# A change to a kernel

A Trainium2 kernel in raw Bass. Each change is traced through the code before it is run; then its result is given, and at the end why.

## The inputs

From the reference program:

~~~python
kernel_name = 'mk_adj_preln_d1_adj_r2_df2ebb'
_drawn_inputs = setup_inputs
def setup_inputs(seed: int=0):
    np.random.seed(seed)
    _w = jnp.asarray
    def _rec_inputs():
        import jax
        import jax.numpy as jnp
        _gk = jax.random.key(seed)
        x = -0.0001538 + 1 * jax.random.normal(jax.random.fold_in(_gk, 1), (32, 256, 384), jnp.float32)
        _a = jax.random.bernoulli(jax.random.fold_in(_gk, 2), 0.0625, (32, 256, 256))
        _a = jnp.logical_or(_a, jnp.eye(256, dtype=bool))
        adj = _a
        return (x, adj)
    x, adj = _rec_inputs()
    def _L0_gnn_setup():
        import jax, jax.numpy as jnp
        import numpy as np
        B, S, H = (4, 1024, 384)
        NUM_HEADS = 6
        HEAD_SIZE = H // NUM_HEADS
        NEG = -9000000000000000.0
        def _heads(x):
            b, s, _ = x.shape
            return x.reshape(b, s, NUM_HEADS, HEAD_SIZE).transpose(0, 2, 1, 3)
        key = jax.random.key(seed)
        ks = jax.random.split(key, 10)
        seq_inputs = jax.random.normal(ks[0], (B, S, H), dtype=jnp.float32)
        gm = jax.random.randint(ks[1], (B, S, S), 0, 2) > 0
        graph_mask = gm | jnp.eye(S, dtype=bool)[None]
        sc = 1.0 / np.sqrt(H)
        Wq = jax.random.normal(ks[2], (H, H), dtype=jnp.float32) * sc
        bq = jnp.zeros((H,), dtype=jnp.float32)
        Wk = jax.random.normal(ks[3], (H, H), dtype=jnp.float32) * sc
        bk = jnp.zeros((H,), dtype=jnp.float32)
        Wv = jax.random.normal(ks[4], (H, H), dtype=jnp.float32) * sc
        bv = jnp.zeros((H,), dtype=jnp.float32)
        Wf = jax.random.normal(ks[5], (H, H), dtype=jnp.float32) * sc
        bf = jnp.zeros((H,), dtype=jnp.float32)
        return {'seq_inputs': seq_inputs, 'Wq': Wq, 'bq': bq, 'Wk': Wk, 'bk': bk, 'Wv': Wv, 'bv': bv, 'Wf': Wf, 'bf': bf, 'graph_mask': graph_mask}
    _L0_gnn_all = _L0_gnn_setup()
    _L0_gnn_in = {k: v for k, v in _L0_gnn_all.items() if k in ('Wq', 'bq', 'Wk', 'bk', 'Wv', 'bv', 'Wf', 'bf')}
    del _L0_gnn_all
    return {'x': x, 'adj': adj, 'L0_gnn_Wq': _L0_gnn_in['Wq'], 'L0_gnn_bq': _L0_gnn_in['bq'], 'L0_gnn_Wk': _L0_gnn_in['Wk'], 'L0_gnn_bk': _L0_gnn_in['bk'], 'L0_gnn_Wv': _L0_gnn_in['Wv'], 'L0_gnn_bv': _L0_gnn_in['bv'], 'L0_gnn_Wf': _L0_gnn_in['Wf'], 'L0_gnn_bf': _L0_gnn_in['bf']}
def setup_inputs(seed=0):
    import zlib
    import numpy as np
    out = dict(_drawn_inputs(seed))
    spreads = {'L0_gnn_bq': (0.0, 0.8),
     'L0_gnn_bk': (0.0, 0.8),
     'L0_gnn_bv': (0.0, 0.1),
     'L0_gnn_bf': (0.0, 0.1)}
    factors = {}
    for name, (base, spread) in spreads.items():
        noise = np.random.default_rng([zlib.crc32(name.encode()), seed]).standard_normal(out[name].shape)
        drawn = base * np.exp(spread * noise) if base else spread * noise
        out[name] = jnp.asarray(drawn.astype(out[name].dtype))
    for name, factor in factors.items():
        out[name] = (out[name] * factor).astype(out[name].dtype)
    return out
~~~

## The kernel

This version passes the check below. Parts that the changes do not touch are left out, as marked.

~~~python
import math
from contextlib import ExitStack
import concourse.bass as bass
from concourse import mybir
F32 = mybir.dt.float32
F16 = mybir.dt.float16
I32 = mybir.dt.int32
ALU = mybir.AluOpType
ACT = mybir.ActivationFunctionType
AX_X = mybir.AxisListType.X
P = 128
HEADS = 6
EPS = 1e-5
NEG = -9000000000000000.0
H_SCALE = 2.0 ** 10
P_SCALE = 2.0 ** 14
P_RAISE = math.log(P_SCALE)
TOP = 2.0 ** 14
LEAST = 2.0 ** -60
LEAST_QK = 2.0 ** -10
W_COL = (0, 1, 4)
EXPONENT = 0x7F800000
WARM_UPS = 22
WARM_UPS_MORE = 14
FAR = 3.0e38
RING = 4
def gnn_attention(nc, x, adj, Wq, bq, Wk, bk, Wv, bv, Wf, bf, out):
    B, S, H = x.shape
    D = H // HEADS
    C = H // P
    QT = S // P
    V1 = D + 1
    UNITS = QT * C
    GROUPS = UNITS // 2
    LAG = 4
    assert D * 2 == P and QT == 2 and C == 3 and B % 2 == 0
    ctx = ExitStack()
    with ctx:
        def sb(name, shape, dt):
            return ctx.enter_context(nc.sbuf_tensor(name, shape, dt))
        def bank(name):
            return ctx.enter_context(nc.psum_tensor(name, [P, 512], F32))
        def sem(name):
            return ctx.enter_context(nc.semaphore(name))
# ... lines 45 to 72 left out
        adj_in = [sb(f"adj_in{p}", [P, QT, S], adj.dtype) for p in range(2)]
        residual = [sb(f"residual{p}", [P, QT, H], F32) for p in range(RING)]
        mask = [sb(f"mask{p}", [P, QT, S], F32) for p in range(2)]
        stats = sb("stats", [P, QT, 6], F32)
        mean_var = sb("mean_var", [P, QT, 2], F32)
        var_s = sb("var_s", [P, QT], F32)
        neg_mean = sb("neg_mean", [P, QT], F32)
        rstd = sb("rstd", [P, QT], F32)
        normed = sb("normed", [P, QT, H], F32)
        h_hi = [sb(f"h_hi{p}", [P, C, S], F16) for p in range(2)]
        h_lo = [sb(f"h_lo{p}", [P, C, S], F16) for p in range(2)]
        qk32 = [sb(f"qk32_{j}", [P, 2, S], F32) for j in range(C)]
        split = [[sb(f"split{p}_{j}", [P, 4, S], F16) for j in range(C)] for p in range(2)]
        v_hi = [sb(f"v_hi{p}", [P, QT, HEADS, V1], F16) for p in range(2)]
        v_lo = [sb(f"v_lo{p}", [P, QT, HEADS, D], F16) for p in range(2)]
        logits = [sb(f"logits{u}", [P, 2, S], F32) for u in range(3)]
        least = [sb(f"least{u}", [P, 2], F32) for u in range(3)]
        raised = [sb(f"raised{u}", [P, 2], F32) for u in range(3)]
        probs = [sb(f"probs{u}", [P, 2, S], F32) for u in range(3)]
        p_rows = [sb(f"p_rows{u}", [P, 2, 2, S], F16) for u in range(UNITS)]
        p_cols = [sb(f"p_cols{u}", [P, 2, 2, QT, P], F16) for u in range(UNITS)]
        inv_sum = [sb(f"inv_sum{t}", [P, HEADS], F32) for t in range(QT)]
        context = [sb(f"context{t}", [P, HEADS, D], F32) for t in range(QT)]
        ct_hi = [sb(f"ct_hi{t}", [P, C, P], F16) for t in range(QT)]
        ct_lo = [sb(f"ct_lo{t}", [P, C, P], F16) for t in range(QT)]
        result = [sb(f"result{t}", [P, H], F32) for t in range(QT)]
        score_bank = [bank("scores0"), bank("scores1")]
# ... lines 100 to 102 left out
        R_HT = ring[0:2]
        R_QK = [ring[0], ring[3], ring[2]]
        R_V = [ring[3], ring[2]]
        R_CT = [ring[1], ring[0]]
        R_OUT = [ring[1], ring[3]]
# ... lines 108 to 129 left out
        moments = sem("moments")
        var_ready = sem("var_ready")
        rstd_ready = sem("rstd_ready")
        norm_ready = sem("norm_ready")
        mask_ready = sem("mask_ready")
        residual_ready = sem("residual_ready")
        ht_ready = sem("ht_ready")
        h_hi_ready = sem("h_hi_ready")
        h_lo_ready = sem("h_lo_ready")
        qk_ready = sem("qk_ready")
        qk32_ready = sem("qk32_ready")
        qk_hi_ready = sem("qk_hi_ready")
        qk_lo_ready = sem("qk_lo_ready")
        v_ready = sem("v_ready")
        v_hi_ready = sem("v_hi_ready")
        v_lo_ready = sem("v_lo_ready")
        scores_ready = sem("scores_ready")
        logits_ready = sem("logits_ready")
        probs_ready = sem("probs_ready")
# ... lines 149 to 159 left out
        ct_lo_ready = sem("ct_lo_ready")
        out_ready = sem("out_ready")
        result_ready = sem("result_ready")
        class Batch:
            def __init__(self, k):
                self.k, self.parity, self.slot = k, k % 2, k % RING
            def __add__(self, n):
                return Batch(self.k + n)
            def exists(self):
                return 0 <= self.k < B
            def count(self, per, extra=0):
                return self.k * per + extra
            def dma_count(self, buffers):
                return (self.k // buffers + 1) * 16
        def wait(eng, s, value):
            if value > 0:
                eng.wait_ge(s, value)
        LAST, PREV = Batch(B - 1), Batch(B - 2)
        last_pt = {4: ring[2], 5: score_bank[0]}
        UP_TO, FROM = slice(0, 2), slice(2, 3)
        def ctx_of(b, t):
            bank = peak_bank if b.k == B - 1 and t == 0 else ctx_bank
            return bank[:, 0:HEADS * V1].rearrange("p (h d) -> p h d", h=HEADS)
        def pair(j):
            return slice(j * P, (j + 1) * P)
        def w_scale(n):
            return f_scale[:, 0:1] if n == 3 else qkv_scale[:, W_COL[n]:W_COL[n] + 1]
        def cycles(cycle):
            for k in range(1, B - 1):
                cycle(Batch(k))
        x_v = x.rearrange("b (t p) h -> b p t h", p=P)
        adj_v = adj.rearrange("b (t p) k -> b p t k", p=P)
        out_v = out.rearrange("b (t p) h -> b t p h", p=P)
        block = ctx.enter_context(nc.Block())
        @block.sync
        def _(sp):
            def load_x(b):
                sp.dma_start(x_in[b.slot][:], x_v[b.k]).then_inc(x_loaded[b.slot], 16)
            def load_adj(b):
                sp.dma_start(adj_in[b.parity][:], adj_v[b.k]).then_inc(adj_loaded[b.parity], 16)
            def store(b, t):
                wait(sp, result_ready, b.count(2, t + 1))
                sp.dma_start(out_v[b.k, t], result[t][:]).then_inc(out_stored[t], 16)
            def transpose_probs(b, u):
                wait(sp, p_lo_ready, b.count(UNITS, u + 1))
                sp.dma_start_transpose(p_cols[u][:].rearrange("p w a s q -> p (w a s) q"),
                                       p_rows[u][:].rearrange("p w a k -> p (w a k)")).then_inc(p_placed[u], 16)
            def load_w(n, W):
                sp.dma_start(w_raw[:, n], W.rearrange("(c p) n -> p c n", p=P)).then_inc(w_in[n], 16)
            def load_w_in_two(n, W, c):
                rows = W.rearrange("(c p) n -> p c n", p=P)
                sp.dma_start(w_raw[:, n, 0:c], rows[:, 0:c]).then_inc(w_in[n], 16)
                sp.dma_start(w_raw[:, n, c:C], rows[:, c:C]).then_inc(w_tail_in, 16)
            load_x(Batch(0))
            load_w(0, Wq)
            load_w_in_two(1, Wk, 2)
            load_w(2, Wv)
# ... lines 217 to 220 left out
            load_adj(Batch(1))
            sp.wait_ge(mask_ready, 2)
            load_adj(Batch(2))
            def cycle(b):
                here, before, front = b.exists(), (b + -1).exists(), (b + 1).exists()
                if before:
                    transpose_probs(b + -1, 4)
                if (b + -2).exists():
                    store(b + -2, 0)
                if before:
                    transpose_probs(b + -1, 5)
                if here:
                    transpose_probs(b, 0)
                if (b + -2).exists():
                    store(b + -2, 1)
                if here and (b + 4).exists():
                    wait(sp, residual_ready, b.count(2, 2))
                    load_x(b + 4)
                if here:
                    transpose_probs(b, 1)
                if here:
                    transpose_probs(b, 2)
                if (b + 3).exists() and front:
                    wait(sp, mask_ready, (b + 1).count(2, 2))
                    load_adj(b + 3)
                if here:
                    transpose_probs(b, 3)
            transpose_probs(Batch(0), 0)
            sp.wait_ge(residual_ready, 2)
            load_x(Batch(4))
            transpose_probs(Batch(0), 1)
            transpose_probs(Batch(0), 2)
            sp.wait_ge(mask_ready, 4)
            load_adj(Batch(3))
            transpose_probs(Batch(0), 3)
            cycles(cycle)
            def store_last(t):
                sp.wait_ge(result_ready, LAST.count(2, t + 1))
                sp.dma_start(out_v[LAST.k, t], normed[:, t]).then_inc(out_stored[t], 16)
            transpose_probs(PREV, 4)
            store(PREV + -1, 0)
            transpose_probs(PREV, 5)
            transpose_probs(LAST, 0)
            store(PREV + -1, 1)
            for u in (1, 2, 3):
# ... lines 266 to 269 left out
            store_last(1)
            for t in range(QT):
                sp.wait_ge(out_stored[t], 16 * (B + 1))
        @block.gpsimd
        def _(pool):
            def normalise(b):
                wait(pool, var_ready, b.count(2, 2))
                pool.tensor_tensor(rstd[:], var_s[:], half[:], ALU.pow).then_inc(rstd_ready, 1)
                pool.wait_ge(rstd_ready, b.count(1, 1))
                wait(pool, ht_ready, b.count(2, 0))
                for t in range(QT):
                    pool.tensor_scalar(normed[:, t], x_in[b.slot][:, t], neg_mean[:, t:t + 1],
                                       rstd[:, t:t + 1], ALU.add, ALU.mult).then_inc(norm_ready, 1)
            def make_mask(b):
                wait(pool, adj_loaded[b.parity], b.dma_count(2))
                wait(pool, logits_ready, (b + -1).count(2 * UNITS, 0))
                for t in range(QT):
                    pool.tensor_scalar(mask[b.parity][:, t], adj_in[b.parity][:, t], -1.0,
                                       mask_scale[:, 0:1], ALU.add, ALU.mult).then_inc(mask_ready, 1)
            def split_lo(b, j):
                wait(pool, qk_hi_ready, b.count(C, j + 1))
                pool.tensor_tensor(split[b.parity][j][:, 0:4:3, :], qk32[j][:], split[b.parity][j][:, 1:3, :],
                                   ALU.subtract).then_inc(qk_lo_ready, 1)
            def add_bias(b):
                wait(pool, x_loaded[b.slot], b.dma_count(RING))
                if (b + -RING).exists():
                    wait(pool, result_ready, (b + -RING).count(2, 2))
                for t in range(QT):
                    pool.tensor_tensor(residual[b.slot][:, t], x_in[b.slot][:, t], bf_full[:],
                                       ALU.add).then_inc(residual_ready, 1)
            def probs_lo(b, u):
                wait(pool, p_hi_ready, b.count(UNITS, u + 1))
                pool.tensor_tensor(p_rows[u][:, 1], probs[u % 3][:], p_rows[u][:, 0],
                                   ALU.subtract).then_inc(p_lo_ready, 1)
            pool.memset(ident[:], 0.0).then_inc(pool_const, 1)
            pool.memset(half[:], -0.5).then_inc(pool_const, 1)
# ... lines 306 to 310 left out
            def chained(count):
                pool.wait_ge(pool_chain, count)
# ... lines 313 to 349 left out
            def cycle(b):
                here, before, front = b.exists(), (b + -1).exists(), (b + 1).exists()
                if before:
                    probs_lo(b + -1, 5)
                if (b + 2).exists():
                    normalise(b + 2)
                if here:
                    probs_lo(b, 0)
                if front:
                    make_mask(b + 1)
                if here:
                    probs_lo(b, 1)
                if front:
                    split_lo(b + 1, 0)
                if here:
                    probs_lo(b, 2)
                if front:
                    split_lo(b + 1, 1)
                if here:
                    probs_lo(b, 3)
                if front:
                    add_bias(b + 1)
                if here:
                    probs_lo(b, 4)
                if front:
                    split_lo(b + 1, 2)
# ... lines 376 to 382 left out
        def _(act):
            def exps(b, u):
                wait(act, p_lo_ready, b.count(UNITS, u - 2))
                wait(act, raised_ready, b.count(UNITS, u + 1))
                for a in range(2):
                    act.activation(probs[u % 3][:, a], logits[u % 3][:, a], ACT.Exp,
                                   bias=raised[u % 3][:, a:a + 1], scale=-1.0).then_inc(probs_ready, 1)
            def probs_hi(b, u):
                wait(act, probs_ready, b.count(2 * UNITS, 2 * u + 2))
                act.activation(p_rows[u][:, 0], probs[u % 3][:], ACT.Copy).then_inc(p_hi_ready, 1)
            def h_hi_part(b):
                for n, (c0, c1, src) in enumerate(((0, 2, R_HT[0]), (2, 3, R_HT[1]))):
                    wait(act, ht_ready, b.count(2, n + 1))
                    act.activation(h_hi[b.parity][:, c0:c1].rearrange("p c s -> p (c s)"),
                                   src[:, 0:(c1 - c0) * S], ACT.Relu).then_inc(h_hi_ready, 1)
            def qk_full(b, j):
                wait(act, qk_ready, b.count(C, j + 1))
                for n in range(2):
                    act.activation(qk32[j][:, n], R_QK[j][:, n * S:(n + 1) * S], ACT.Identity,
                                   bias=qk_bias_s[:, n, j:j + 1], scale=qkv_ratio[:, n:n + 1])\
                       .then_inc(qk32_ready, 1)
            def v_hi_part(b, t):
                wait(act, v_ready, b.count(2, t + 1))
                act.activation(v_hi[b.parity][:, t, :, 0:D], R_V[t][:, 0:H].rearrange("p (h d) -> p h d", d=D),
                               ACT.Copy, scale=qkv_ratio[:, 2:3]).then_inc(v_hi_ready, 1)
            def context_hi(b, t):
                wait(act, ct_ready, b.count(2, t + 1))
                act.activation(ct_hi[t][:].rearrange("p c q -> p (c q)"), R_CT[t][:, 0:H],
                               ACT.Copy).then_inc(ct_hi_ready, 1)
            def weights_hi(n, cols=slice(0, H)):
                act.activation(w_hi[:, n, :, cols], w_raw[:, n, :, cols], ACT.Copy,
                               scale=w_scale(n)).then_inc(w_hi_ready, 1)
            def load_column(dst, src):
                act.dma_start(dst, src.rearrange("(c p) -> p c", p=P),
                              allow_slow_non_contiguous=True).then_inc(small_in, 16)
# ... lines 418 to 441 left out
            act.activation(bf_full[:], ctx_bank[:, 0:H], ACT.Copy).then_inc(bf_ready, 1)
            h_hi_part(Batch(1))
            exps(Batch(0), 0)
            probs_hi(Batch(0), 0)
            v_hi_part(Batch(0), 0)
            exps(Batch(0), 1)
            v_hi_part(Batch(0), 1)
            probs_hi(Batch(0), 1)
            qk_full(Batch(1), 0)
            exps(Batch(0), 2)
            probs_hi(Batch(0), 2)
            qk_full(Batch(1), 1)
            exps(Batch(0), 3)
            probs_hi(Batch(0), 3)
            qk_full(Batch(1), 2)
            exps(Batch(0), 4)
            probs_hi(Batch(0), 4)
            exps(Batch(0), 5)
            probs_hi(Batch(0), 5)
            v_hi_part(Batch(1), 0)
            act.wait_ge(scales_ready, 3)
            weights_hi(3)
            def cycle(b):
                here, before, front = b.exists(), (b + -1).exists(), (b + 1).exists()
                if front:
                    h_hi_part(b + 1)
                if here:
                    exps(b, 0)
                    probs_hi(b, 0)
                if here:
                    v_hi_part(b, 1)
                    exps(b, 1)
                    probs_hi(b, 1)
                if front:
                    qk_full(b + 1, 0)
                if before:
                    context_hi(b + -1, 0)
                if here:
                    exps(b, 2)
                    probs_hi(b, 2)
                if front:
                    qk_full(b + 1, 1)
                if here:
                    exps(b, 3)
                    probs_hi(b, 3)
                if front:
                    qk_full(b + 1, 2)
                if here:
                    exps(b, 4)
                    probs_hi(b, 4)
                if before:
                    context_hi(b + -1, 1)
                if here:
                    exps(b, 5)
                    probs_hi(b, 5)
                if front:
                    v_hi_part(b + 1, 0)
            cycles(cycle)
            def turned_hi(u, nth):
                act.wait_ge(pt_ready, nth)
                act.activation(p_cols[u][:, 0].rearrange("p a s q -> p (a s q)"), last_pt[u][:],
                               ACT.Copy).then_inc(pt_hi_ready, 1)
            def context_hi_last(chunks, nth):
                act.wait_ge(ct_ready, LAST.count(2, nth))
                act.activation(ct_hi[1][:, chunks].rearrange("p c q -> p (c q)"),
                               R_CT[1][:, chunks.start * P:chunks.stop * P], ACT.Copy).then_inc(ct_hi_ready, 1)
# ... lines 508 to 526 left out
        def _(dve):
            chain = [0]
            def step(*instructions):
                for i in instructions:
                    i.then_inc(dve_chain, 1)
                chain[0] += len(instructions)
                dve.wait_ge(dve_chain, chain[0])
            def mask_and_max(b, u):
                t, j = u // C, u % C
                wait(dve, scores_ready, b.count(GROUPS, u // 2 + 1))
                if u == 0:
                    wait(dve, mask_ready, b.count(2, 2))
                wait(dve, probs_ready, b.count(2 * UNITS, 2 * u - 4))
                for a in range(2):
                    dve.tensor_tensor_reduce(
                        out=logits[u % 3][:, a], in0=score_bank[a][:, u % 2 * S:(u % 2 + 1) * S],
                        in1=mask[b.parity][:, t], scale=logit_unscale[:, 0:1], scalar=FAR,
                        op0=ALU.add, op1=ALU.min, accum_out=least[u % 3][:, a:a + 1]).then_inc(logits_ready, 1)
                dve.wait_ge(logits_ready, b.count(2 * UNITS, 2 * u + 2))
                dve.tensor_scalar(raised[u % 3][:], least[u % 3][:], P_RAISE, None, ALU.add).then_inc(raised_ready, 1)
            def h_lo_part(b):
                for n, (c0, c1, src) in enumerate(((0, 2, R_HT[0]), (2, 3, R_HT[1]))):
                    wait(dve, h_hi_ready, b.count(2, n + 1))
                    dve.scalar_tensor_tensor(
                        out=h_lo[b.parity][:, c0:c1].rearrange("p c s -> p (c s)"), in0=src[:, 0:(c1 - c0) * S],
                        scalar=0.0, in1=h_hi[b.parity][:, c0:c1].rearrange("p c s -> p (c s)"),
                        op0=ALU.max, op1=ALU.subtract).then_inc(h_lo_ready, 1)
            def qk_hi_part(b, j):
                wait(dve, qk32_ready, b.count(2 * C, 2 * j + 2))
                dve.tensor_copy(split[b.parity][j][:, 1:3], qk32[j][:]).then_inc(qk_hi_ready, 1)
            def v_lo_part(b, t):
                wait(dve, v_hi_ready, b.count(2, t + 1))
                dve.scalar_tensor_tensor(
                    out=v_lo[b.parity][:, t], in0=R_V[t][:, 0:H].rearrange("p (h d) -> p h d", d=D),
                    scalar=qkv_ratio[:, 2:3], in1=v_hi[b.parity][:, t, :, 0:D],
                    op0=ALU.mult, op1=ALU.subtract).then_inc(v_lo_ready, 1)
            def divide(b, t):
                wait(dve, ctx_ready, b.count(UNITS, C * (t + 1)))
                ctx_ps = ctx_of(b, t)
                dve.reciprocal(inv_sum[t][:], ctx_ps[:, :, D]).then_inc(inv_ready, 1)
                dve.wait_ge(inv_ready, b.count(2, t + 1))
                dve.tensor_tensor(context[t][:], ctx_ps[:, :, 0:D],
                                  inv_sum[t][:].unsqueeze(2).to_broadcast([P, HEADS, D]),
                                  ALU.mult).then_inc(context_ready, 1)
            def context_lo(b, t):
                wait(dve, ct_hi_ready, b.count(2, t + 1))
                dve.tensor_tensor(ct_lo[t][:].rearrange("p c q -> p (c q)"), R_CT[t][:, 0:H],
                                  ct_hi[t][:].rearrange("p c q -> p (c q)"),
                                  ALU.subtract).then_inc(ct_lo_ready, 1)
            def finish(b, t):
                wait(dve, out_ready, b.count(2, t + 1))
                wait(dve, residual_ready, b.count(2, t + 1))
                wait(dve, out_stored[t], b.count(16, 16))
                dve.scalar_tensor_tensor(out=result[t][:], in0=R_OUT[t][:, 0:H], scalar=out_unscale[:, 0:1],
                                         in1=residual[b.slot][:, t], op0=ALU.mult,
                                         op1=ALU.add).then_inc(result_ready, 1)
            def layer_stats(b, parts):
                if 0 in parts:
                    wait(dve, x_loaded[b.slot], b.dma_count(RING))
                for t in parts:
                    dve.bn_stats(out=stats[:, t], in_=x_in[b.slot][:, t]).then_inc(moments, 1)
            def layer_moments(b):
                for t in range(QT):
                    dve.wait_ge(moments, b.count(4, t + 1))
                    dve.bn_aggr(out=mean_var[:, t], in_=stats[:, t]).then_inc(moments, 1)
                dve.wait_ge(moments, b.count(4, 4))
                wait(dve, norm_ready, b.count(2, 0))
                dve.tensor_scalar(var_s[:], mean_var[:, :, 1], EPS, H_SCALE ** -2, ALU.add,
                                  ALU.mult).then_inc(var_ready, 1)
                dve.tensor_scalar(neg_mean[:], mean_var[:, :, 0], -1.0, None,
                                  ALU.mult).then_inc(var_ready, 1)
            def weight_peak(n, out, c0=0, c1=C):
                return dve.tensor_reduce(out, w_raw[:, n, c0:c1].rearrange("p c n -> p (c n)"), AX_X, ALU.max,
                                         apply_absolute_value=True)
            def powers(cols, bounds, scales, unscales, nth):
                step(dve.tensor_scalar(bounds[:, cols].bitcast(I32), bounds[:, cols].bitcast(I32), EXPONENT, None,
                                       ALU.bitwise_and))
                step(dve.tensor_scalar(unscales[:, cols], bounds[:, cols], 1.0 / TOP, None, ALU.mult))
                dve.reciprocal(scales[:, cols], unscales[:, cols]).then_inc(scales_ready, 1)
                dve.wait_ge(scales_ready, nth)
            def join_peaks(spread, cols, nth):
                dve.wait_ge(peaks_spread, nth)
                n = cols.stop - cols.start
                dve.tensor_reduce(peak_all[:, cols], spread[:, 0:n * P].rearrange("p (n q) -> p n q", n=n), AX_X,
                                  ALU.max).then_inc(peaks_joined, 1)
                dve.wait_ge(peaks_joined, nth)
            def weights_lo(n, nth, cols=slice(0, H)):
                dve.wait_ge(w_hi_ready, nth)
                dve.scalar_tensor_tensor(
                    out=w_lo[:, n, :, cols], in0=w_raw[:, n, :, cols], scalar=w_scale(n),
                    in1=w_hi[:, n, :, cols], op0=ALU.mult, op1=ALU.subtract).then_inc(w_lo_ready, 1)
            for t in range(QT):
                dve.sem_inc(out_stored[t], 16)
# ... lines 620 to 633 left out
            step(weight_peak(1, peak_tail[:], 2, 3))
            dve.tensor_tensor(peak[:, 1:2], peak[:, 1:2], peak_tail[:], ALU.max).then_inc(peak_ready, 1)
            join_peaks(peak_bank, slice(0, 4), 1)
            step(dve.tensor_scalar(qkv_bound[:, 0:2], peak_all[:, 0:2], LEAST, None, ALU.max),
# ... lines 638 to 660 left out
            def scale_output():
                join_peaks(peak_bank, slice(5, 6), 3)
                step(dve.tensor_scalar(f_bound[:], peak_all[:, 5:6], LEAST, None, ALU.max))
                powers(slice(0, 1), f_bound, f_scale, f_unscale, 3)
                step(dve.tensor_tensor(out_unscale[:], qkv_unscale[:, 5:6], f_unscale[:], ALU.mult))
# ... lines 666 to 674 left out
            layer_moments(Batch(2))
            mask_and_max(Batch(0), 3)
            qk_hi_part(Batch(1), 0)
            scale_output()
            mask_and_max(Batch(0), 4)
            qk_hi_part(Batch(1), 1)
            layer_stats(Batch(3), (0,))
            qk_hi_part(Batch(1), 2)
            mask_and_max(Batch(0), 5)
            layer_stats(Batch(3), (1,))
            layer_moments(Batch(3))
            def cycle(b):
                here, before, front = b.exists(), (b + -1).exists(), (b + 1).exists()
                if here:
                    mask_and_max(b, 0)
                if before:
                    divide(b + -1, 0)
                if front:
                    h_lo_part(b + 1)
                if here:
                    mask_and_max(b, 1)
                if here:
                    v_lo_part(b, 0)
                    v_lo_part(b, 1)
                if b.k == 1:
                    weights_lo(3, 8)
                if (b + -2).exists():
                    finish(b + -2, 1)
                if here:
                    mask_and_max(b, 2)
                if front:
                    qk_hi_part(b + 1, 0)
                if before:
                    context_lo(b + -1, 0)
                if here:
                    mask_and_max(b, 3)
                if before:
                    divide(b + -1, 1)
                if front:
                    qk_hi_part(b + 1, 1)
                if (b + 3).exists():
                    layer_stats(b + 3, (0,))
                if here:
                    mask_and_max(b, 4)
                if front:
                    qk_hi_part(b + 1, 2)
                if (b + 3).exists():
                    layer_stats(b + 3, (1,))
                    layer_moments(b + 3)
                if here:
                    mask_and_max(b, 5)
                if before:
                    finish(b + -1, 0)
                    context_lo(b + -1, 1)
            cycles(cycle)
            def turned_lo(u, nth):
                dve.wait_ge(pt_hi_ready, nth)
                dve.tensor_tensor(p_cols[u][:, 1].rearrange("p a s q -> p (a s q)"), last_pt[u][:],
                                  p_cols[u][:, 0].rearrange("p a s q -> p (a s q)"),
                                  ALU.subtract).then_inc(pt_lo_ready, 1)
            def divide_last(chunks, units, nth):
                h = slice(2 * chunks.start, 2 * chunks.stop)
                ctx_ps = ctx_of(LAST, 1)
                dve.wait_ge(ctx_ready, LAST.count(UNITS, units))
                dve.reciprocal(inv_sum[1][:, h], ctx_ps[:, h, D]).then_inc(inv_ready, 1)
                dve.wait_ge(inv_ready, LAST.count(2, nth))
                dve.tensor_tensor(context[1][:, h], ctx_ps[:, h, 0:D],
                                  inv_sum[1][:, h].unsqueeze(2).to_broadcast([P, h.stop - h.start, D]),
                                  ALU.mult).then_inc(context_ready, 1)
            def context_lo_last(chunks, nth):
                dve.wait_ge(ct_hi_ready, LAST.count(2, nth))
                dve.tensor_tensor(ct_lo[1][:, chunks].rearrange("p c q -> p (c q)"),
                                  R_CT[1][:, chunks.start * P:chunks.stop * P],
                                  ct_hi[1][:, chunks].rearrange("p c q -> p (c q)"),
                                  ALU.subtract).then_inc(ct_lo_ready, 1)
            def finish_last(t):
                dve.wait_ge(out_ready, LAST.count(2, t + 1))
                dve.wait_ge(residual_ready, LAST.count(2, t + 1))
                dve.scalar_tensor_tensor(out=normed[:, t], in0=R_OUT[t][:, 0:H], scalar=out_unscale[:, 0:1],
                                         in1=residual[LAST.slot][:, t], op0=ALU.mult,
                                         op1=ALU.add).then_inc(result_ready, 1)
            mask_and_max(LAST, 0)
            mask_and_max(LAST, 1)
# ... lines 758 to 781 left out
        def _(pe):
            def three(out_ap, a_hi, a_lo, m_hi, m_lo, first, last):
                pe.matmul(out_ap, a_hi, m_hi, start=first, stop=False)
                pe.matmul(out_ap, a_hi, m_lo, start=False, stop=False)
                return pe.matmul(out_ap, a_lo, m_hi, start=False, stop=last)
            def transpose_h(b):
                for t in range(QT):
                    wait(pe, norm_ready, b.count(2, t + 1))
                for n, (c0, c1, dst) in enumerate(((0, 2, R_HT[0]), (2, 3, R_HT[1]))):
                    if (b + -3).exists():
                        if n == 0:
                            wait(pe, ct_lo_ready, (b + -3).count(2, 2))
                        else:
                            wait(pe, result_ready, (b + -3).count(2, 1))
                    for c in range(c0, c1):
                        for t in range(QT):
                            o = (c - c0) * S + t * P
                            mm = pe.transpose(dst[:, o:o + P], normed[:, t, c * P:(c + 1) * P], ident[:])
                    mm.then_inc(ht_ready, 1)
            def project_qk(b, j, parts=(0, 1)):
                if j == 0:
                    wait(pe, h_lo_ready, b.count(2, 2))
                if j == 1 and (b + -3).exists():
                    wait(pe, result_ready, (b + -3).count(2, 2))
                elif j == 1 and (b + -1).exists():
                    wait(pe, v_lo_ready, (b + -1).count(2, 1))
                if j == 2 and (b + -1).exists():
                    wait(pe, v_lo_ready, (b + -1).count(2, 2))
                for n in parts:
                    if not (b + -1).exists():
                        pe.wait_ge(w_lo_ready, 2 * j + n + 1)
                    for c in range(C):
                        col = pair(j)
                        mm = three(R_QK[j][:, n * S:(n + 1) * S], w_hi[:, n, c, col], w_lo[:, n, c, col],
                                   h_hi[b.parity][:, c], h_lo[b.parity][:, c], c == 0, c == C - 1)
                if 1 in parts:
                    mm.then_inc(qk_ready, 1)
            def project_v(b, t, chunks=range(C)):
                if not (b + -1).exists():
                    pe.wait_ge(w_lo_ready, 7)
                    pe.wait_ge(ones_ready, 2)
                if 0 in chunks:
                    wait(pe, qk32_ready, b.count(2 * C, 4 + 2 * t))
                for c in chunks:
                    tok = slice(t * P, (t + 1) * P)
                    mm = three(R_V[t][:, 0:H], h_hi[b.parity][:, c, tok], h_lo[b.parity][:, c, tok],
                               w_hi[:, 2, c], w_lo[:, 2, c], c == 0, c == C - 1)
                if C - 1 in chunks:
                    mm.then_inc(v_ready, 1)
            def scores(b, g):
                for u in (2 * g, 2 * g + 1):
                    if u < C:
                        wait(pe, qk_hi_ready, b.count(C, u + 1))
                        wait(pe, qk_lo_ready, b.count(C, u + 1))
                wait(pe, logits_ready, b.count(2 * UNITS, 4 * g))
                for u in (2 * g, 2 * g + 1):
                    t, tile = u // C, split[b.parity][u % C]
                    for n, (q, k) in enumerate(((1, 2), (1, 3), (0, 2))):
                        for a in range(2):
                            own = slice(D * a, D * a + D)
                            mm = pe.matmul(score_bank[a][:, u % 2 * S:(u % 2 + 1) * S],
                                           tile[own, q, t * P:(t + 1) * P], tile[own, k],
                                           start=(n == 0), stop=(n == 2))
                mm.then_inc(scores_ready, 1)
            def apply_probs(b, u):
                t, j = u // C, u % C
                ctx_ps = ctx_of(b, t)
                if b.k == B - 1 and u >= 4:
                    pe.wait_ge(pt_lo_ready, u - 3)
                else:
                    wait(pe, p_placed[u], b.count(16, 16))
                if u == 0:
                    wait(pe, v_lo_ready, b.count(2, 2))
                if b.k == B - 1 and u == C:
                    pe.wait_ge(context_ready, b.count(2, 0))
                elif j == 0 and b.k != B - 1:
                    wait(pe, context_ready, b.count(2, t))
                for a in range(2):
                    h = 2 * j + a
                    for s in range(QT):
                        hi, lo = p_cols[u][:, 0, a, s], p_cols[u][:, 1, a, s]
                        vh, vl = v_hi[b.parity][:, s, h], v_lo[b.parity][:, s, h]
                        pe.matmul(ctx_ps[:, h], hi, vh, start=(s == 0), stop=False)
                        pe.matmul(ctx_ps[:, h, 0:D], hi, vl, start=False, stop=False)
                        mm = pe.matmul(ctx_ps[:, h], lo, vh, start=False, stop=(s == QT - 1))
                mm.then_inc(ctx_ready, 1)
            def transpose_context(b, t):
                wait(pe, context_ready, b.count(2, t + 1))
                if t == 0 and (b + -1).exists():
                    wait(pe, result_ready, (b + -1).count(2, 1))
                if t == 1 and (b + 2).exists():
                    wait(pe, qk32_ready, (b + 2).count(2 * C, 2))
                for c in range(C):
                    mm = pe.transpose(R_CT[t][:, c * P:(c + 1) * P],
                                      context[t][:, 2 * c:2 * c + 2].rearrange("p h d -> p (h d)"), ident[:])
                mm.then_inc(ct_ready, 1)
            def project_out(b, t):
                wait(pe, ct_lo_ready, b.count(2, t + 1))
                if t == 1 and (b + 2).exists():
                    wait(pe, v_lo_ready, (b + 2).count(2, 1))
                for c in range(C):
                    mm = three(R_OUT[t][:, 0:H], ct_hi[t][:, c], ct_lo[t][:, c],
                               w_hi[:, 3, c], w_lo[:, 3, c], c == 0, c == C - 1)
                mm.then_inc(out_ready, 1)
            pe.wait_ge(dve_chain, 1)
            for _ in range(WARM_UPS):
                pe.matmul(ring[2][:, 0:P], zeros[:], zeros[:], start=True, stop=True)
            def spread_peaks(bank, cols):
                for n in range(cols.start, cols.stop):
                    o = (n - cols.start) * P
                    mm = pe.transpose(bank[:, o:o + P], peak[:, n:n + 1].to_broadcast([P, P]), ident[:])
                mm.then_inc(peaks_spread, 1)
            pe.wait_ge(pool_const, 4)
            transpose_h(Batch(0))
# ... lines 896 to 909 left out
            for c in range(C):
                mm = pe.matmul(ctx_bank[:, 0:H], bv_wide[:, c], w_raw[:, 3, c], start=False, stop=(c == C - 1))
            mm.then_inc(bias_ps_ready, 1)
            transpose_h(Batch(1))
            project_v(Batch(0), 0)
# ... lines 915 to 928 left out
            def cycle(b):
                here, before, front = b.exists(), (b + -1).exists(), (b + 1).exists()
                def attend(u):
                    if here and u % 2 == 0:
                        scores(b, u // 2)
                    if u < LAG:
                        if before:
                            apply_probs(b + -1, UNITS - LAG + u)
                    elif here:
                        apply_probs(b, u - LAG)
                attend(0)
                if front:
                    transpose_h(b + 1)
                if (b + -2).exists():
                    project_out(b + -2, 1)
                attend(1)
                if front:
                    project_qk(b + 1, 0)
                attend(2)
                if before:
                    transpose_context(b + -1, 0)
                if front:
                    project_qk(b + 1, 1)
                attend(3)
                if front:
                    project_qk(b + 1, 2)
                attend(4)
                if b.k == 1:
                    pe.wait_ge(w_lo_ready, 8)
                if before:
                    project_out(b + -1, 0)
                if front:
                    project_v(b + 1, 0, (0,))
                attend(5)
                if before:
                    transpose_context(b + -1, 1)
                if front:
                    project_v(b + 1, 0, (1, 2))
                    project_v(b + 1, 1)
            cycles(cycle)
            def turn_probs(u):
                if u == 4:
                    pe.wait_ge(v_lo_ready, LAST.count(2, 2))
                else:
                    pe.wait_ge(logits_ready, LAST.count(2 * UNITS, 2 * UNITS))
                for a in range(2):
                    pe.wait_ge(probs_ready, LAST.count(2 * UNITS, 2 * u + a + 1))
                    for n in range(QT):
                        o = (a * QT + n) * P
                        mm = pe.transpose(last_pt[u][:, o:o + P], probs[u % 3][:, a, n * P:(n + 1) * P], ident[:])
                mm.then_inc(pt_ready, 1)
            def transpose_context_last(chunks, nth):
                pe.wait_ge(context_ready, LAST.count(2, nth))
                for c in range(chunks.start, chunks.stop):
                    mm = pe.transpose(R_CT[1][:, c * P:(c + 1) * P],
                                      context[1][:, 2 * c:2 * c + 2].rearrange("p h d -> p (h d)"), ident[:])
                mm.then_inc(ct_ready, 1)
            def project_out_last(chunks, nth):
                pe.wait_ge(ct_lo_ready, LAST.count(2, nth))
                for c in range(chunks.start, chunks.stop):
                    mm = three(R_OUT[1][:, 0:H], ct_hi[1][:, c], ct_lo[1][:, c],
                               w_hi[:, 3, c], w_lo[:, 3, c], c == 0, c == C - 1)
                if chunks.stop == C:
                    mm.then_inc(out_ready, 1)
            scores(LAST, 0)
            apply_probs(PREV, 2)
# ... lines 995 to 1018 left out
_INS = ['x', 'adj', 'L0_gnn_Wq', 'L0_gnn_bq', 'L0_gnn_Wk', 'L0_gnn_bk', 'L0_gnn_Wv', 'L0_gnn_bv',
        'L0_gnn_Wf', 'L0_gnn_bf']
def kernel(**inputs):
# ... lines 1022 to 1027 left out
    for name in _INS:
        a = _np.ascontiguousarray(inputs[name])
        arrays[f"in_{name}_dram"] = a
        args.append(nc.dram_tensor(f"in_{name}_dram", a.shape, _mybir.dt.from_np(a.dtype), kind="ExternalInput").ap())
    args.append(nc.dram_tensor("out_0_dram", inputs['x'].shape, F32, kind="ExternalOutput").ap())
# ... lines 1033 to 1036 left out
~~~

## The check

Each version is built for the chip and then run in the instruction-level simulator with its race detector on. The run must end, and the outputs must be finite and agree with the reference within bounds. A version can fail by a data race, a semaphore race, a deadlock, NaN or inf, wrong values, a read of memory that it has not written, or a refusal by the build. The simulator fills memory that was never written with NaN and refuses most reads of bytes that still belong to an earlier tile.

## Change 1, to the kernel above

~~~diff
--- before.py
+++ after.py
@@ -79,8 +79,8 @@
         neg_mean = sb("neg_mean", [P, QT], F32)
         rstd = sb("rstd", [P, QT], F32)
         normed = sb("normed", [P, QT, H], F32)
-        h_hi = [sb(f"h_hi{p}", [P, C, S], F16) for p in range(2)]
-        h_lo = [sb(f"h_lo{p}", [P, C, S], F16) for p in range(2)]
+        h_rows = sb("h_rows", [P, 2, C, QT, P], F16)
+        h_cols = [sb(f"h_cols{p}", [P, 2, C, S], F16) for p in range(2)]
         qk32 = [sb(f"qk32_{j}", [P, 2, S], F32) for j in range(C)]
         split = [[sb(f"split{p}_{j}", [P, 4, S], F16) for j in range(C)] for p in range(2)]
         v_hi = [sb(f"v_hi{p}", [P, QT, HEADS, V1], F16) for p in range(2)]
@@ -136,6 +136,7 @@
         ht_ready = sem("ht_ready")
         h_hi_ready = sem("h_hi_ready")
         h_lo_ready = sem("h_lo_ready")
+        h_placed = sem("h_placed")
         qk_ready = sem("qk_ready")
         qk32_ready = sem("qk32_ready")
         qk_hi_ready = sem("qk_hi_ready")
@@ -184,6 +185,7 @@
             return slice(j * P, (j + 1) * P)
         def w_scale(n):
             return f_scale[:, 0:1] if n == 3 else qkv_scale[:, W_COL[n]:W_COL[n] + 1]
+        BY_PE = 2
         def cycles(cycle):
             for k in range(1, B - 1):
                 cycle(Batch(k))
@@ -204,6 +206,10 @@
                 wait(sp, p_lo_ready, b.count(UNITS, u + 1))
                 sp.dma_start_transpose(p_cols[u][:].rearrange("p w a s q -> p (w a s) q"),
                                        p_rows[u][:].rearrange("p w a k -> p (w a k)")).then_inc(p_placed[u], 16)
+            def transpose_h(b):
+                wait(sp, h_lo_ready, b.count(2, 2))
+                sp.dma_start_transpose(h_cols[b.parity][:].rearrange("p w c (t k) -> p (w c t) k", k=P),
+                                       h_rows[:].rearrange("p w c t n -> p (w c t n)")).then_inc(h_placed, 16)
             def load_w(n, W):
                 sp.dma_start(w_raw[:, n], W.rearrange("(c p) n -> p c n", p=P)).then_inc(w_in[n], 16)
             def load_w_in_two(n, W, c):
@@ -238,6 +244,8 @@
                     load_x(b + 4)
                 if here:
                     transpose_probs(b, 1)
+                if (b + 2).exists():
+                    transpose_h(b + 2)
                 if here:
                     transpose_probs(b, 2)
                 if (b + 3).exists() and front:
@@ -276,7 +284,7 @@
                 wait(pool, var_ready, b.count(2, 2))
                 pool.tensor_tensor(rstd[:], var_s[:], half[:], ALU.pow).then_inc(rstd_ready, 1)
                 pool.wait_ge(rstd_ready, b.count(1, 1))
-                wait(pool, ht_ready, b.count(2, 0))
+                wait(pool, ht_ready if b.k <= BY_PE else h_lo_ready, b.count(2, 0))
                 for t in range(QT):
                     pool.tensor_scalar(normed[:, t], x_in[b.slot][:, t], neg_mean[:, t:t + 1],
                                        rstd[:, t:t + 1], ALU.add, ALU.mult).then_inc(norm_ready, 1)
@@ -393,8 +401,14 @@
             def h_hi_part(b):
                 for n, (c0, c1, src) in enumerate(((0, 2, R_HT[0]), (2, 3, R_HT[1]))):
                     wait(act, ht_ready, b.count(2, n + 1))
-                    act.activation(h_hi[b.parity][:, c0:c1].rearrange("p c s -> p (c s)"),
+                    act.activation(h_cols[b.parity][:, 0, c0:c1].rearrange("p c s -> p (c s)"),
                                    src[:, 0:(c1 - c0) * S], ACT.Relu).then_inc(h_hi_ready, 1)
+            def h_hi_rows(b):
+                wait(act, h_placed, (b.k - BY_PE) * 16)
+                for t in range(QT):
+                    wait(act, norm_ready, b.count(2, t + 1))
+                    act.activation(h_rows[:, 0, :, t], normed[:, t].rearrange("p (c n) -> p c n", n=P),
+                                   ACT.Relu).then_inc(h_hi_ready, 1)
             def qk_full(b, j):
                 wait(act, qk_ready, b.count(C, j + 1))
                 for n in range(2):
@@ -463,7 +477,7 @@
             weights_hi(3)
             def cycle(b):
                 here, before, front = b.exists(), (b + -1).exists(), (b + 1).exists()
-                if front:
+                if b.k == 0:
                     h_hi_part(b + 1)
                 if here:
                     exps(b, 0)
@@ -474,6 +488,8 @@
                     probs_hi(b, 1)
                 if front:
                     qk_full(b + 1, 0)
+                if (b + 2).exists():
+                    h_hi_rows(b + 2)
                 if before:
                     context_hi(b + -1, 0)
                 if here:
@@ -548,9 +564,15 @@
                 for n, (c0, c1, src) in enumerate(((0, 2, R_HT[0]), (2, 3, R_HT[1]))):
                     wait(dve, h_hi_ready, b.count(2, n + 1))
                     dve.scalar_tensor_tensor(
-                        out=h_lo[b.parity][:, c0:c1].rearrange("p c s -> p (c s)"), in0=src[:, 0:(c1 - c0) * S],
-                        scalar=0.0, in1=h_hi[b.parity][:, c0:c1].rearrange("p c s -> p (c s)"),
+                        out=h_cols[b.parity][:, 1, c0:c1].rearrange("p c s -> p (c s)"), in0=src[:, 0:(c1 - c0) * S],
+                        scalar=0.0, in1=h_cols[b.parity][:, 0, c0:c1].rearrange("p c s -> p (c s)"),
                         op0=ALU.max, op1=ALU.subtract).then_inc(h_lo_ready, 1)
+            def h_lo_rows(b):
+                for t in range(QT):
+                    wait(dve, h_hi_ready, b.count(2, t + 1))
+                    dve.scalar_tensor_tensor(
+                        out=h_rows[:, 1, :, t], in0=normed[:, t].rearrange("p (c n) -> p c n", n=P),
+                        scalar=0.0, in1=h_rows[:, 0, :, t], op0=ALU.max, op1=ALU.subtract).then_inc(h_lo_ready, 1)
             def qk_hi_part(b, j):
                 wait(dve, qk32_ready, b.count(2 * C, 2 * j + 2))
                 dve.tensor_copy(split[b.parity][j][:, 1:3], qk32[j][:]).then_inc(qk_hi_ready, 1)
@@ -689,7 +711,7 @@
                     mask_and_max(b, 0)
                 if before:
                     divide(b + -1, 0)
-                if front:
+                if b.k == 0:
                     h_lo_part(b + 1)
                 if here:
                     mask_and_max(b, 1)
@@ -706,6 +728,8 @@
                     qk_hi_part(b + 1, 0)
                 if before:
                     context_lo(b + -1, 0)
+                if (b + 2).exists():
+                    h_lo_rows(b + 2)
                 if here:
                     mask_and_max(b, 3)
                 if before:
@@ -788,19 +812,18 @@
                 for t in range(QT):
                     wait(pe, norm_ready, b.count(2, t + 1))
                 for n, (c0, c1, dst) in enumerate(((0, 2, R_HT[0]), (2, 3, R_HT[1]))):
-                    if (b + -3).exists():
-                        if n == 0:
-                            wait(pe, ct_lo_ready, (b + -3).count(2, 2))
-                        else:
-                            wait(pe, result_ready, (b + -3).count(2, 1))
                     for c in range(c0, c1):
                         for t in range(QT):
                             o = (c - c0) * S + t * P
                             mm = pe.transpose(dst[:, o:o + P], normed[:, t, c * P:(c + 1) * P], ident[:])
                     mm.then_inc(ht_ready, 1)
             def project_qk(b, j, parts=(0, 1)):
-                if j == 0:
+                if j == 0 and b.k < BY_PE:
                     wait(pe, h_lo_ready, b.count(2, 2))
+                elif j == 0:
+                    wait(pe, h_placed, (b.k - BY_PE + 1) * 16)
+                if j == 0 and (b + -3).exists():
+                    wait(pe, ct_lo_ready, (b + -3).count(2, 2))
                 if j == 1 and (b + -3).exists():
                     wait(pe, result_ready, (b + -3).count(2, 2))
                 elif j == 1 and (b + -1).exists():
@@ -813,7 +836,7 @@
                     for c in range(C):
                         col = pair(j)
                         mm = three(R_QK[j][:, n * S:(n + 1) * S], w_hi[:, n, c, col], w_lo[:, n, c, col],
-                                   h_hi[b.parity][:, c], h_lo[b.parity][:, c], c == 0, c == C - 1)
+                                   h_cols[b.parity][:, 0, c], h_cols[b.parity][:, 1, c], c == 0, c == C - 1)
                 if 1 in parts:
                     mm.then_inc(qk_ready, 1)
             def project_v(b, t, chunks=range(C)):
@@ -824,7 +847,7 @@
                     wait(pe, qk32_ready, b.count(2 * C, 4 + 2 * t))
                 for c in chunks:
                     tok = slice(t * P, (t + 1) * P)
-                    mm = three(R_V[t][:, 0:H], h_hi[b.parity][:, c, tok], h_lo[b.parity][:, c, tok],
+                    mm = three(R_V[t][:, 0:H], h_cols[b.parity][:, 0, c, tok], h_cols[b.parity][:, 1, c, tok],
                                w_hi[:, 2, c], w_lo[:, 2, c], c == 0, c == C - 1)
                 if C - 1 in chunks:
                     mm.then_inc(v_ready, 1)
@@ -937,7 +960,7 @@
                     elif here:
                         apply_probs(b, u - LAG)
                 attend(0)
-                if front:
+                if b.k == 0:
                     transpose_h(b + 1)
                 if (b + -2).exists():
                     project_out(b + -2, 1)
~~~

### Trace

1. The hunks, in order.
- Buffers: `h_hi`/`h_lo` become `h_cols[2]`, [128, 2, 3, 256] F16, plus one `h_rows`, [128, 2, 3, 2, 128] F16.
- New semaphore `h_placed`.
- New constant `BY_PE = 2`.
- SP: new `transpose_h(b)`, called in the cycle for `b + 2`.
- Pool: `normalise` waits on `ht_ready` up to batch 2, and on `h_lo_ready` from batch 3.
- ACT: `h_hi_part` writes `h_cols`; new `h_hi_rows`, called for `b + 2`; the cycle's `h_hi_part(b + 1)` now runs only when `b.k == 0`.
- DVE: the same shape of change with `h_lo_part` and `h_lo_rows`.
- PE: ring waits leave `transpose_h`; `project_qk` waits `h_placed` and, for the ring, `ct_lo_ready`; operands are renamed in `project_qk` and `project_v`; the cycle's `transpose_h(b + 1)` now runs only when `b.k == 0`.

2. Are the sizes and operands legal? `h_cols` takes 2·2·3·256·2 = 6144 bytes per partition, the same as the four old tiles. `h_rows` adds 3072. The printed large tiles come to roughly 143 KiB when `x_in` and the weights are estimated from their use, far from the 208 KiB or so that is usable, so 3 KiB does not matter. The DMA transpose reads [128, 1536] F16 from SBUF and writes [128, 12, 128] F16 in SBUF. That is a 2-byte dtype, 128 partitions, issued from SP. The Trainium skill's DMA page asks for a hardware-descriptor queue, an SBUF destination, 2-byte elements and a multiple of 16 partitions, and all of these hold.

3. Does the transposed layout match the readers? Source block (w, c, t), column n, partition p holds token t·128+p and feature c·128+n. The destination puts n on the partition and p at `k`, in block (w, c, t). Since `h_cols[:, w, c, t*128+k]` is what `h_cols[b.parity][:, 0, c, tok]` reads, the layout agrees.

4. Are the new ACT and DVE operands well shaped? `h_rows[:, 0, :, t]` is [128, 3, 128], and `normed[:, t].rearrange("p (c n) -> p c n", n=P)` is the same. Both lie in SBUF from partition 0. The low part is max(normed, 0) minus the high part, as in the old form.

5. Which batches does each route serve? `cycles` reads `for k in range(1, B - 1): cycle(Batch(k))`, and B = 32, so k runs from 1 to 30. `b.k == 0` is therefore never true inside any cycle. Batch 1 is covered by the prologue: `h_hi_part(Batch(1))` on ACT and `transpose_h(Batch(1))` on PE are both printed there. The DVE prologue's h part for batch 1 sits in left-out lines that the diff leaves alone.

6. The calls for batch 2 onward: `if (b + 2).exists(): h_hi_rows(b + 2)`. The first trip, b = 1, handles batch 3. A middle trip, b = 10, handles batch 12. At b = 29 it is batch 31, and at b = 30 batch 32 does not exist. The same indices apply to `h_lo_rows` on DVE and `transpose_h` on SP. Who handles batch 2? In the old code it was `if front: h_hi_part(b + 1)` at b = 1. That call is now gated by `b.k == 0` and does not run.

7. Could the left-out prologue lines serve batch 2? `h_hi_rows`, `h_lo_rows` and SP's `transpose_h` are names that the diff itself introduces, and every added line of the diff is printed. Unchanged lines cannot call them. The hunk offsets also carry no hidden insertion: the ACT hunk at 393/401 adds 6 lines, and the next stands at 463/477. An old-route call for batch 2 in the prologue would have duplicated cycle(1) in the passing version. Batch 2 therefore has no producer for its h data.

8. Counts by hand. After batches 0 and 1, `ht_ready` = 4, `h_hi_ready` = 4, `h_lo_ready` = 4 and `h_placed` = 0.
- PE, cycle(1): `project_qk(Batch(2), 0)` has k = 2, not below `BY_PE`, so it runs `wait(pe, h_placed, (b.k - BY_PE + 1) * 16)`, a wait for 16.
- SP, the only incrementer of `h_placed`: its first call is `transpose_h(Batch(3))`, which waits `h_lo_ready` ≥ 3·2+2 = 8.
- DVE: `h_lo_rows(Batch(3))` waits `h_hi_ready` ≥ 7.
- ACT: `h_hi_rows(Batch(3))` first waits `h_placed` ≥ (3−2)·16 = 16, after `qk_full(Batch(2), 0)`, which itself waits `qk_ready` ≥ 2·3+1 = 7 from the PE.
- Pool: `normalise(Batch(3))`, early in cycle(1), waits `h_lo_ready` ≥ 6 while the value is 4.

9. Does any increment break this? `h_lo_ready` is raised by `h_lo_part` (batches 0 and 1 only) and `h_lo_rows` (from batch 3). `h_lo_rows` sits behind `qk_hi_part(Batch(2), 0)`, which needs `qk32_ready` from the ACT, which needs the PE. The PE needs `h_placed`, SP needs `h_lo_ready` 8, and that needs the DVE. The loop is closed on every schedule. Pool waits forever at 6 as well, so `norm_ready` never reaches 7.

10. Could something else fail before the stop? The PE reaches its wait after `attend(0)` and `attend(1)` of cycle(1); `project_out(b - 2)` does not exist at b = 1. Those attends are unchanged and keep their waits. The removed ring waits in PE `transpose_h` applied only when `(b + -3).exists()`, and batches 0 and 1 never met them. `normed` for batch 3 is never written, because Pool stops first. `h_rows` is never written or read. ACT stops at `qk_full(Batch(2), 0)`, with `exps(1, 1)` and `probs_hi(1, 1)` before it unchanged. No unordered access is added before the stop.

11. The removed ring waits, had the run gone on: ring[0] in `project_qk(b, 0)` now waits for `ct_lo_ready` of b − 3 at 2, which covers `R_CT[1]`. ring[1] is no longer written for h. That part closes.

12. Weighing. The shapes, the space, the layout and the moved ring wait hold. The missing batch 2 is certain: PE stands at `h_placed` ≥ 16, and Pool at `h_lo_ready` ≥ 6 against 4. The forecast is that the run never ends and is reported as a deadlock during cycle(1).

Verdict before the run: it deadlocks (chance of passing: 2 in 100).

### Result

The version deadlocked.

~~~text
DeadlockException: Deadlock detected!
simulate(): machine quiescent with 45 timeline(s) still parked — deadlock:
  core 0 I-1890: parked on SemWait { wait: SyncWait { sync_type: semaphore, id: 145, ant_name: Some("qk_ready"), wait_mode: sem_ge_imm, wait_value: Some(7), wait_reg: None }, receive_overhead_ns: 8 }
  core 0 I-3862: parked on SemWait { wait: SyncWait { sync_type: semaphore, id: 152, ant_name: Some("scores_ready"), wait_mode: sem_ge_imm, wait_value: Some(5), wait_reg: None }, receive_overhead_ns: 11 }
  core 0 I-6716: parked on SemWait { wait: SyncWait { sync_type: semaphore, id: 144, ant_name: Some("h_placed"), wait_mode: sem_ge_imm, wait_value: Some(16), wait_reg: None }, receive_overhead_ns: 29 }
[cut]
~~~

## Trying a fix

Steps 6 to 9 found this fault: batch 2 has no producer. In the cut message, `h_placed` 16 is the PE's `project_qk(Batch(2), 0)`, `qk_ready` 7 the ACT's `qk_full(Batch(2), 0)`, `scores_ready` 5 the DVE's `mask_and_max(Batch(1), 2)`. The prologues must send batch 2 by rows.

~~~diff
--- before.py
+++ after.py
@@ -262,4 +262,5 @@
             load_adj(Batch(3))
             transpose_probs(Batch(0), 3)
+            transpose_h(Batch(2))
             cycles(cycle)
             def store_last(t):
@@ -476,4 +477,5 @@
             act.wait_ge(scales_ready, 3)
             weights_hi(3)
+            h_hi_rows(Batch(2))
             def cycle(b):
                 here, before, front = b.exists(), (b + -1).exists(), (b + 1).exists()
@@ -706,4 +708,5 @@
             layer_stats(Batch(3), (1,))
             layer_moments(Batch(3))
+            h_lo_rows(Batch(2))
             def cycle(b):
                 here, before, front = b.exists(), (b + -1).exists(), (b + 1).exists()
~~~

Batch 2 raises `h_hi_ready` and `h_lo_ready` to 6 and `h_placed` to 16, which frees the PE, Pool and later batches. `layer_moments(Batch(3))` already waits for `norm_ready` 6, so batch 2's normalisation likely sits in Pool's prologue. `v_hi_part(Batch(0), 1)` precedes the transpose's chain, so batch 0's readers of `h_cols[0]` are done. No space is added. The remaining risk is a race on the row route, which the deadlock hid, or a left-out line. Chance of passing: 88 in 100.

The patched version passed the check.

The run confirms that the three added calls, placed in the prologues, end the deadlock and that the row route's results stay within bounds; the patched version was not run on a chip. That `normalise(Batch(2))` sits in Pool's prologue was inferred from the wait for `norm_ready` 6, as those lines are left out. The patch cures the fault and keeps the change. In the ACT's order `h_hi_rows(Batch(2))` stands behind all of batch 0's `exps` and `weights_hi(3)`, while in `cycle` the call comes before `exps(b, 2)`.

## Why change 1 failed

The deciding rule comes from the code: a wait whose increments all lie behind it never ends. Before the change `if front:` ran the h calls at b = 1, so cycle(1) made batch 2's h in time for its own projection. Looking two batches ahead moves that work into the hand-written prologues. A chip would hang too, as the Trainium skill's hang page says of unsatisfiable semaphore waits; not run.

The trace in hindsight. The forecast was right. Steps 5 to 8 decided it, by running `range(1, B - 1)` by hand and comparing 16 with 0 on `h_placed` and 6 with 4 on `h_lo_ready`. Step 9 places `h_lo_rows` behind `qk_hi_part(Batch(2), 0)`, which holds, though the message shows DVE stopping earlier, in `mask_and_max(Batch(1), 2)`. Step 7 rested on left-out prologue lines; the deadlock and the pass with three added calls bear it out. Step 2's space total rested on estimated tiles; the version was built and simulated, so it fitted. The patched version keeps the layout of step 3 and the ring wait of step 11, and passes with both.

To carry over. When a change alters how many batches ahead a stage of a software pipeline runs, list which call produces each early batch, given the loop's real first index, and compare the first consumer's wait with the increments that can come before it.
